# Two column halves for the weighted-sum and final PSUM accumulators, with per-head final matmuls and a reordered PE and ACT schedule

A Trainium2 kernel in raw Bass, reviewed for correctness before it was run.

## The reference

~~~python
import numpy as np
import jax
import jax.numpy as jnp
def _softmax(x, axis=-1):
    return jax.nn.softmax(x, axis=axis)
def _gelu(x):
    return jax.nn.gelu(x, approximate=True)
def _silu(x):
    return jax.nn.silu(x)
def _sigmoid(x):
    return jax.nn.sigmoid(x)
def _layernorm(x, axis=-1, eps=1e-5):
    m = jnp.mean(x, axis=axis, keepdims=True)
    v = jnp.var(x, axis=axis, keepdims=True)
    return (x - m) / jnp.sqrt(v + eps)
def _scatter_add(tgt, idx, src, axis=0):
    return tgt.at[idx].add(src)
def _segment_sum(src, seg, n):
    return jax.ops.segment_sum(src, seg, n)
kernel_name = 'mk_adj_resnorm_d1_adj_64_1c9e1d'
def setup_inputs(seed: int = 0):
    np.random.seed(seed)
    _w = jnp.asarray
    def _rec_inputs():
        import jax
        import jax.numpy as jnp
        _gk = jax.random.key(seed)
        x = -0.0001071 + 1.001 * jax.random.normal(jax.random.fold_in(_gk, 1), (8, 3000, 64), jnp.float32)
        _w = (1.0 + jnp.arange(3000, dtype=jnp.float32)) ** -0.5
        _w = _w / _w.mean()
        _pij = jnp.clip(0.00133333 * _w[:, None] * _w[None, :], 0.0, 1.0)
        _a = jax.random.uniform(jax.random.fold_in(_gk, 2), (8, 3000, 3000)) < _pij
        _af = _a.astype(jnp.float32)
        adj = _af
        return x, adj
    x, adj = _rec_inputs()
    def _L0_gnn_setup():
        import jax, jax.numpy as jnp
        import numpy as np
        B, N, F = (2, 3000, 64)
        H, OUT, ATT = (4, 16, 16)
        DENSITY = 0.01
        key = jax.random.key(seed)
        ks = jax.random.split(key, 6)
        h = jax.random.normal(ks[0], (B, N, F), dtype=jnp.float32)
        a = (jax.random.uniform(ks[1], (B, N, N)) < DENSITY).astype(jnp.float32)
        glorot = lambda k, shape: jax.random.uniform(k, shape, jnp.float32, -1.0, 1.0) * jnp.sqrt(6.0 / (shape[-2] + shape[-1]))
        kernel = glorot(ks[2], (H, F, OUT))
        attention_kernel = glorot(ks[3], (H, F, ATT))
        attention_kernel_2 = glorot(ks[4], (H, F, ATT))
        bias = jax.random.normal(ks[5], (1, 1, H, OUT), dtype=jnp.float32) * 0.01
        return {'h': h, 'a': a, 'kernel': kernel, 'attention_kernel': attention_kernel, 'attention_kernel_2': attention_kernel_2, 'bias': bias}
    _L0_gnn_all = _L0_gnn_setup()
    _L0_gnn_in = {k: v for k, v in _L0_gnn_all.items() if k in ('kernel', 'attention_kernel', 'attention_kernel_2', 'bias', )}
    del _L0_gnn_all
    return {
        "x": x,
        "adj": adj,
        "L0_gnn_kernel": _L0_gnn_in["kernel"],
        "L0_gnn_attention_kernel": _L0_gnn_in["attention_kernel"],
        "L0_gnn_attention_kernel_2": _L0_gnn_in["attention_kernel_2"],
        "L0_gnn_bias": _L0_gnn_in["bias"],
    }
def reference(x, adj, L0_gnn_kernel, L0_gnn_attention_kernel, L0_gnn_attention_kernel_2, L0_gnn_bias):
    import jax
    import jax.numpy as jnp
    def _L0_gnn_ref(h, a, kernel, attention_kernel, attention_kernel_2, bias):
        import jax, jax.numpy as jnp
        import numpy as np
        B, N, F = (2, 3000, 64)
        H, OUT, ATT = (4, 16, 16)
        DENSITY = 0.01
        feats = jnp.einsum('bnf,hfo->bhno', h, kernel)
        f_self = jnp.einsum('bnf,hfd->hbnd', h, attention_kernel)
        f_other = jnp.einsum('bnf,hfd->hbdn', h, attention_kernel_2)
        a_h = a[None]
        scores = jnp.einsum('hbnd,hbdm->hbnm', f_self, f_other)
        masked = a_h * scores
        masked = jnp.where(masked >= 0, masked, 0.2 * masked)
        masked = masked / jnp.sqrt(jnp.float32(ATT))
        masked = masked + jnp.where(a_h == 0, jnp.float32(-1000000000.0), jnp.float32(0.0))
        attn = jax.nn.softmax(masked, axis=-1)
        attn = attn * jnp.where(a_h == 0, jnp.float32(0.0), jnp.float32(1.0))
        attn = jnp.transpose(attn, (1, 0, 2, 3))
        node_features = jnp.einsum('bhnm,bhmo->bhno', attn, feats)
        node_features = node_features + jnp.transpose(bias, (0, 2, 1, 3))
        node_features = jax.nn.relu(node_features)
        node_features = jnp.transpose(node_features, (0, 2, 1, 3))
        return node_features.reshape(-1, N, H * OUT)
    x = _layernorm(x + _L0_gnn_ref(x, adj, L0_gnn_kernel, L0_gnn_attention_kernel, L0_gnn_attention_kernel_2, L0_gnn_bias), axis=-1)
    return x
_drawn_inputs = setup_inputs
def setup_inputs(seed=0):
    import zlib
    import numpy as np
    out = dict(_drawn_inputs(seed))
    spreads = {}
    factors = {'L0_gnn_bias': 8.0}
    for name, (base, spread) in spreads.items():
        noise = np.random.default_rng([zlib.crc32(name.encode()), seed]).standard_normal(out[name].shape)
        drawn = base * np.exp(spread * noise) if base else spread * noise
        out[name] = jnp.asarray(drawn.astype(out[name].dtype))
    for name, factor in factors.items():
        out[name] = (out[name] * factor).astype(out[name].dtype)
    return out
~~~

## The kernel before

This version passed the check below.

~~~python
import concourse.bass as bass
from concourse import mybir
from contextlib import ExitStack
B, N, F = 8, 3000, 64
HEADS, OUT, ATT = 4, 16, 16
ROWS = 125
TILES = N // ROWS
PAIRS = TILES // 2
ALL_TILES = B * TILES
UNITS = ALL_TILES * HEADS
SPAN = 500
GROUPS = N // (2 * SPAN)
BLOCKS = 4
STEPS = TILES // BLOCKS
EXPS = 3
LAG = 3
POOL_COLS = 1700
COPIES = 4
PENALTY = 3.0e37
FLOOR = -1.0e30
SLOPE = 0.2
EPS = 1e-5
Q_PART = (0, 1, 2, 0, 1, 2, 0, 1)
K_PART = (0, 0, 0, 1, 1, 1, 2, 2)
VW = 32
def gat_kernel(nc, x, adj, w_feat, w_self, w_other, bias, out):
    fp32, bf16 = mybir.dt.float32, mybir.dt.bfloat16
    ALU, ACT, AX = mybir.AluOpType, mybir.ActivationFunctionType, mybir.AxisListType
    x_rows = x.rearrange("b n f -> (b n) f")
    adj_rows = adj.rearrange("b n m -> (b n) m")
    out_rows = out.rearrange("b n f -> (b n) f")
    qk_dram = nc.dram_tensor("qk_parts", [B, 2, HEADS, 3, ATT, N], bf16, kind="Internal").ap()
    v_dram = nc.dram_tensor("values", [B, HEADS, ROWS, TILES * VW], fp32, kind="Internal").ap()
    qk_rows = qk_dram.rearrange("b s h t d n -> (b s h t d) n")
    HEAD_ROWS = 3 * ATT
    ctx = ExitStack()
    with ctx:
        def sb(name, shape, dt=fp32):
            return ctx.enter_context(nc.sbuf_tensor(name, shape, dt))
        def sem(name):
            return ctx.enter_context(nc.semaphore(name))
        ident = sb("ident", [128, 128])
        stack = sb("stack", [128, VW])
        w_qk = sb("w_qk", [F, 2 * HEADS * ATT])
        w_v = sb("w_v", [F, HEADS * OUT])
        bias_rows = sb("bias_rows", [ROWS, HEADS * OUT])
        minus_half = sb("minus_half", [ROWS, 1])
        parts = sb("parts", [128, 2, 3, N], bf16)
        v_prep = sb("v_prep", [ROWS, HEADS, TILES, VW])
        k_sb = sb("k_sb", [128, HEADS, N], bf16)
        v_sb = sb("v_sb", [ROWS, HEADS, TILES, VW])
        q_sb = sb("q_sb", [128, 2, HEADS, ROWS], bf16)
        pen = sb("pen", [ROWS, 2, N])
        probs = sb("probs", [128, HEADS, N])
        relu = sb("relu", [ROWS, 2, POOL_COLS])
        rest = probs[:, 0, :]
        xT_odd = sb("xT_odd", [F, N])
        xT = [probs[0:F, 1, :], xT_odd[:, :]]
        x_all = [probs[0:ROWS, 2 + c, 0:TILES * F].rearrange("p (t f) -> p t f", t=TILES) for c in range(2)]
        probsT = sb("probsT", [ROWS, COPIES, BLOCKS * ROWS])
        group_max = sb("group_max", [ROWS, HEADS, GROUPS])
        row_max = sb("row_max", [ROWS, HEADS])
        neg_max = sb("neg_max", [ROWS, HEADS])
        shift = sb("shift", [ROWS, HEADS])
        sums = sb("sums", [128, 2, HEADS, ROWS])
        x_in = sb("x_in", [ROWS, 2, F])
        den = sb("den", [ROWS, 2, HEADS])
        attended = sb("attended", [ROWS, 2, F])
        pre = sb("pre", [ROWS, F])
        pre2 = sb("pre2", [ROWS, 2, F])
        bn = sb("bn", [ROWS, 2, 6])
        moments = sb("moments", [ROWS, 2, 2])
        spread = sb("spread", [ROWS, 2, 2])
        y_out = sb("y_out", [ROWS, 2, F])
        bank = [ctx.enter_context(nc.psum_tensor(f"bank{i}", [128, 2 if i < 2 else 1, 512], fp32))
                for i in range(6)]
        scores_ps = [bank[0], bank[1]]
        transposed_ps = [bank[2], bank[3]]
        sums_ps = bank[4]
        final_ps = bank[5]
        const_loaded = sem("const_loaded")
        const_made = sem("const_made")
        stack_made = sem("stack_made")
        x_all_loaded = [sem(f"x_all_loaded{c}") for c in range(2)]
        prep_xT = sem("prep_xT")
        prep_xT_copied = sem("prep_xT_copied")
        prep_qk = sem("prep_qk")
        prep_first = sem("prep_first")
        prep_rest = sem("prep_rest")
        prep_second = sem("prep_second")
        prep_third = sem("prep_third")
        prep_v = sem("prep_v")
        prep_v_copied = sem("prep_v_copied")
        parts_stored = [sem(f"parts_stored{c}") for c in range(2)]
        values_stored = sem("values_stored")
        k_loaded = [sem(f"k_loaded{h}") for h in range(HEADS)]
        v_loaded = [sem(f"v_loaded{h}") for h in range(HEADS)]
        q_loaded = [sem(f"q_loaded{j}") for j in range(2)]
        adj_loaded = [sem(f"adj_loaded{j}") for j in range(2)]
        x_loaded = [sem(f"x_loaded{j}") for j in range(2)]
        out_stored = [sem(f"out_stored{j}") for j in range(2)]
        pen_ready = sem("pen_ready")
        scores_ready = sem("scores_ready")
        masked_ready = sem("masked_ready")
        dve_small = sem("dve_small")
        shift_ready = sem("shift_ready")
        leaky_ready = sem("leaky_ready")
        relu_ready = sem("relu_ready")
        added_ready = sem("added_ready")
        exp_ready = sem("exp_ready")
        transposed_ready = sem("transposed_ready")
        copied_ready = sem("copied_ready")
        weighted_done = sem("weighted_done")
        sums_copied = sem("sums_copied")
        final_ready = sem("final_ready")
        den_step = sem("den_step")
        attended_ready = sem("attended_ready")
        bn_ready = sem("bn_ready")
        moments_ready = sem("moments_ready")
        out_step = sem("out_step")
        block = ctx.enter_context(nc.Block())
        def all_pairs(engine, body):
            body(0, 0, True)
            with engine.Fori(1, PAIRS) as p:
                body(0, p, False)
            with engine.Fori(1, B) as b:
                with engine.Fori(0, PAIRS) as p:
                    body(b, p, False)
        POOL_STEPS = 6
        OUT_START = 4 * POOL_STEPS
        ATTENDED_START = 1
        def all_graphs(engine, body):
            for c in range(2):
                body(c, c, c == 0)
            with engine.Fori(1, B // 2) as q:
                for c in range(2):
                    body(2 * q + c, c, False)
        def group(g):
            return slice(2 * g * SPAN, 2 * (g + 1) * SPAN)
        def alone(engine, semaphore, value):
            engine.wait_ge(const_made, 5)
            engine.wait_ge(semaphore, value)
        @block.sync
        def _(sp):
            sp.dma_start(w_qk[:, 0:64].rearrange("f (h d) -> f h d", h=HEADS),
                         w_self.rearrange("h f d -> f h d")).then_inc(const_loaded, 16)
            sp.dma_start(w_qk[:, 64:128].rearrange("f (h d) -> f h d", h=HEADS),
                         w_other.rearrange("h f d -> f h d")).then_inc(const_loaded, 16)
            sp.dma_start(w_v[:, :].rearrange("f (h d) -> f h d", h=HEADS),
                         w_feat.rearrange("h f d -> f h d")).then_inc(const_loaded, 16)
            sp.dma_start(bias_rows[:, :],
                         bias.rearrange("a b h o -> (a b) (h o)").broadcast_to([ROWS, HEADS * OUT])
                         ).then_inc(const_loaded, 16)
            def load_graph(b, c, first):
                if not (isinstance(b, int) and b < 2):
                    sp.wait_ge(prep_xT, (b - 1) * STEPS)
                sp.dma_start(x_all[c], x_rows[bass.ds(b * N, N), :].rearrange("(t p) f -> p t f", p=ROWS)
                             ).then_inc(x_all_loaded[c], 16)
            def store_graph(b, c, first):
                for t, done in ((0, prep_first), (1, prep_second), (2, prep_third)):
                    sp.wait_ge(done, (b + 1) * STEPS)
                    for side in range(2):
                        sp.dma_start(qk_dram.rearrange("b s h t d n -> (b s) h t d n")
                                     [bass.ds(2 * b + side, 1), :, t, :, :].rearrange("a h d n -> (a h) d n"),
                                     parts[64 * side:64 * side + 64, c, t, :]).then_inc(parts_stored[c], 16)
                sp.wait_ge(prep_v_copied, (b + 1) * 3)
                sp.dma_start(v_dram.rearrange("b h p c -> (b h) p c")[bass.ds(b * HEADS, HEADS), :, :]
                             .rearrange("h p c -> p h c"),
                             v_prep[:, :, :, :].rearrange("p h t c -> p h (t c)")).then_inc(values_stored, 16)
            def load_adj(b, p, j, first):
                i = b * TILES + 2 * p + j
                if not first:
                    sp.wait_ge(masked_ready, (i - 1) * (HEADS * GROUPS))
                for lo, hi in ((0, 112), (112, ROWS)):
                    sp.dma_start(pen[lo:hi, j, :], adj_rows[bass.ds(i * ROWS + lo, hi - lo), :]
                                 ).then_inc(adj_loaded[j], 16)
            load_graph(0, 0, True)
            load_graph(1, 1, True)
            for j in range(2):
                load_adj(0, 0, j, True)
            store_graph(0, 0, True)
            load_graph(2, 0, False)
            store_graph(1, 1, False)
            load_graph(3, 1, False)
            with sp.Fori(1, B // 2 - 1) as q:
                for c in range(2):
                    store_graph(2 * q + c, c, False)
                    load_graph(2 * q + c + 2, c, False)
            store_graph(B - 2, 0, False)
            sp.wait_ge(parts_stored[0], B // 2 * 6 * 16)
            sp.wait_ge(values_stored, (B - 1) * 16)
            def load_q(b, p, j):
                for lo, rows in ((0, 3 * ATT), (3 * ATT, 3 * ATT), (6 * ATT, 2 * ATT)):
                    sp.dma_start(q_sb[lo:lo + rows, j, :, :],
                                 qk_rows[bass.ds(b * (2 * HEADS * HEAD_ROWS), HEADS * HEAD_ROWS),
                                         bass.ds((2 * p + j) * ROWS, ROWS)]
                                 .rearrange("(h r) n -> r h n", h=HEADS)[0:rows, :, :]
                                 ).then_inc(q_loaded[j], 16)
            def load_k(b, first):
                for h in range(HEADS):
                    if not first:
                        sp.wait_ge(scores_ready, b * (TILES * HEADS * GROUPS) - (HEADS - 1 - h) * GROUPS)
                    for g in range(8):
                        sp.dma_start(k_sb[g * ATT:(g + 1) * ATT, h, :],
                                     qk_rows[bass.ds(b * (2 * HEADS * HEAD_ROWS)
                                                     + ((HEADS + h) * 3 + K_PART[g]) * ATT, ATT), :]
                                     ).then_inc(k_loaded[h], 16)
            def load_v(b, first):
                for h in range(HEADS):
                    if not first:
                        sp.wait_ge(weighted_done, b * (TILES * HEADS * STEPS) - (HEADS - 1 - h) * STEPS)
                    sp.dma_start(v_sb[:, h, :, :].rearrange("p t c -> p (t c)"),
                                 v_dram.rearrange("b h p c -> (b h p) c")
                                 [bass.ds((b * HEADS + h) * ROWS, ROWS), :]).then_inc(v_loaded[h], 16)
            def load_first_pair(b, first):
                if not first:
                    load_adj(b, 0, 0, False)
                load_q(b, 0, 0)
                load_k(b, first)
                if not first:
                    load_adj(b, 0, 1, False)
                load_q(b, 0, 1)
                load_v(b, first)
            def load_pairs(b):
                with sp.Fori(1, PAIRS) as p:
                    for j in range(2):
                        load_adj(b, p, j, False)
                        load_q(b, p, j)
            load_first_pair(0, True)
            store_graph(B - 1, 1, False)
            sp.wait_ge(parts_stored[1], B // 2 * 6 * 16)
            sp.wait_ge(values_stored, B * 16)
            load_pairs(0)
            with sp.Fori(1, B) as b:
                load_first_pair(b, False)
                load_pairs(b)
        @block.gpsimd
        def _(pool):
            pool.memset(ident[:, :], 0.0).then_inc(const_made, 1)
            pool.memset(minus_half[:, :], -0.5).then_inc(const_made, 1)
            pool.memset(v_prep[:, :, :, :], 0.0).then_inc(const_made, 1)
            pool.wait_ge(const_made, 3)
            pool.memset(v_prep[:, :, :, OUT:OUT + 1], 1.0).then_inc(const_made, 1)
            pool.affine_select(out=ident[:, :], in_=ident[:, :], compare_op=ALU.not_equal, fill=1.0,
                               base=0, pattern=[[-1, 128]], channel_multiplier=1).then_inc(const_made, 1)
            pool.wait_ge(const_loaded, 64)
            pool.sem_inc(out_step, OUT_START)
            for j in range(2):
                pool.dma_start(x_in[:, j, :], x_rows[j * ROWS:(j + 1) * ROWS, :]).then_inc(x_loaded[j], 16)
            def penalty(i, j, rounds):
                alone(pool, adj_loaded[j], rounds * 32)
                pool.tensor_scalar(pen[:, j, :], pen[:, j, :], -1.0, PENALTY, ALU.add, ALU.mult
                                   ).then_inc(pen_ready, 1)
            def add_relu(v, h):
                pool.wait_ge(relu_ready, v + 1)
                pool.tensor_tensor(probs[0:ROWS, h, 0:POOL_COLS], probs[0:ROWS, h, 0:POOL_COLS],
                                   relu[:, h % 2, :], ALU.add).then_inc(added_ready, 1)
            def residual(i, j, rounds, more):
                base = OUT_START + i * POOL_STEPS
                pool.wait_ge(attended_ready, i + 1 + ATTENDED_START)
                pool.wait_ge(out_step, base)
                pool.tensor_tensor(pre[:, :], attended[:, j, :], bias_rows[:, :], ALU.add).then_inc(out_step, 1)
                alone(pool, out_step, base + 1)
                pool.tensor_scalar(pre[:, :], pre[:, :], 0.0, None, ALU.max).then_inc(out_step, 1)
                pool.wait_ge(out_step, base + 2)
                pool.wait_ge(x_loaded[j], rounds * 16)
                pool.tensor_tensor(pre2[:, j, :], pre[:, :], x_in[:, j, :], ALU.add).then_inc(out_step, 1)
                pool.wait_ge(out_step, base + 3)
                if more:
                    pool.dma_start(x_in[:, j, :], x_rows[bass.ds((i + 2) * ROWS, ROWS), :]
                                   ).then_inc(x_loaded[j], 16)
            def normalised(i, j, rounds, first):
                base = OUT_START + i * POOL_STEPS
                alone(pool, moments_ready, i + 1)
                pool.tensor_scalar(spread[:, j, 0:1], moments[:, j, 1:2], EPS, None, ALU.add
                                   ).then_inc(out_step, 1)
                pool.wait_ge(out_step, base + 4)
                pool.tensor_tensor(spread[:, j, 1:2], spread[:, j, 0:1], minus_half[:, :], ALU.pow
                                   ).then_inc(out_step, 1)
                alone(pool, out_step, base + 5)
                if not first:
                    alone(pool, out_stored[j], (rounds - 1) * 16)
                pool.tensor_scalar(y_out[:, j, :], pre2[:, j, :], moments[:, j, 0:1], spread[:, j, 1:2],
                                   ALU.subtract, ALU.mult).then_inc(out_step, 1)
                pool.wait_ge(out_step, base + 6)
                pool.dma_start(out_rows[bass.ds(i * ROWS, ROWS), :], y_out[:, j, :]
                               ).then_inc(out_stored[j], 16)
            penalty(0, 0, 1)
            def pair(p, begin, end):
                for j in range(2):
                    i = 2 * p + j
                    for h in range(HEADS):
                        if not (begin and i == 0 and h == 0):
                            add_relu(i * HEADS + h - 1, (h - 1) % HEADS)
                        if h == 0 and not (begin and i < 3):
                            normalised(i - 3, 1 - j, p - 1 + j, begin and i < 5)
                        if h == 1 and not (end and j == 1):
                            penalty(i + 1, 1 - j, p + 1 + j)
                        if h == 2 and not (begin and i < 2):
                            residual(i - 2, j, p, True)
            pair(0, True, False)
            pair(1, True, False)
            pair(2, True, False)
            with pool.Fori(3, ALL_TILES // 2 - 1) as p:
                pair(p, False, False)
            pair(ALL_TILES // 2 - 1, False, True)
            add_relu(UNITS - 1, HEADS - 1)
            normalised(ALL_TILES - 3, 1, ALL_TILES // 2 - 1, False)
            for j in range(2):
                residual(ALL_TILES - 2 + j, j, ALL_TILES // 2, False)
                normalised(ALL_TILES - 2 + j, j, ALL_TILES // 2, False)
            for j in range(2):
                pool.wait_ge(out_stored[j], ALL_TILES // 2 * 16)
        @block.scalar
        def _(act):
            def project_graph(b, c, first):
                for s in range(STEPS):
                    act.wait_ge(prep_xT, b * STEPS + s + 1)
                    if s == 0 and not (isinstance(b, int) and b < 2):
                        act.wait_ge(prep_v, (b - 1) * 3)
                        act.wait_ge(prep_qk, (b - 1) * STEPS)
                    act.activation(xT[c][:, s * SPAN:(s + 1) * SPAN], bank[2 + s % 2][0:F, 0, 0:SPAN],
                                   ACT.Copy).then_inc(prep_xT_copied, 1)
                if not (isinstance(b, int) and b < 2):
                    act.wait_ge(parts_stored[c], (b - c) * (3 * 16))
                for s in range(STEPS + 1):
                    if s < STEPS:
                        act.wait_ge(prep_qk, b * STEPS + s + 1)
                        act.activation(parts[:, c, 0, s * SPAN:(s + 1) * SPAN],
                                       bank[s % 2][:, (s // 2) % 2, 0:SPAN], ACT.Copy).then_inc(prep_first, 1)
                    if s > 0:
                        act.wait_ge(prep_rest, b * STEPS + s)
                        act.activation(parts[:, c, 1, (s - 1) * SPAN:s * SPAN],
                                       rest[:, (s - 1) * SPAN:s * SPAN], ACT.Copy).then_inc(prep_second, 1)
            all_graphs(act, project_graph)
            def copy_step(v, hv, s):
                n = v * STEPS + s
                act.wait_ge(transposed_ready, n + 1)
                if not (isinstance(n, int) and n < COPIES):
                    act.wait_ge(weighted_done, n - COPIES + 1)
                act.activation(probsT[:, (2 * hv + s) % COPIES, :],
                               transposed_ps[s % 2][0:ROWS, 0, 0:BLOCKS * ROWS],
                               ACT.Copy).then_inc(copied_ready, 1)
            def exps(v, h, g):
                cols = slice(g * (N // EXPS), (g + 1) * (N // EXPS))
                if g == 0:
                    act.wait_ge(shift_ready, v + 1)
                    act.wait_ge(leaky_ready, v + 1)
                    act.wait_ge(added_ready, v + 1)
                act.activation(probs[0:ROWS, h, cols], probs[0:ROWS, h, cols], ACT.Exp,
                               bias=shift[:, h:h + 1], scale=SLOPE / ATT ** 0.5).then_inc(exp_ready, 1)
            def copy_sums(v, h, i, j, wait):
                act.wait_ge(weighted_done, (v + 1) * STEPS)
                if wait:
                    act.wait_ge(final_ready, i - 1)
                act.activation(sums[:, 1 - j, h, :], sums_ps[:, 0, 0:ROWS], ACT.Copy).then_inc(sums_copied, 1)
            ORDER = "CSECCECCEC"
            def position(u, i, j, h, wait, begin, end):
                n = u if begin else LAG + 2
                e = c = 0
                for what in ORDER:
                    if what == "C":
                        if n >= LAG and end < LAG:
                            copy_step(u - LAG, (h - LAG) % HEADS, c)
                        c += 1
                    elif what == "S":
                        if n >= LAG + 1:
                            copy_sums(u - LAG - 1, h, i, j, wait)
                    else:
                        if n >= LAG - 1 and end < LAG - 1:
                            exps(u - LAG + 1, (h - LAG + 1) % HEADS, e)
                        e += 1
            def pair(b, p, first):
                for j in range(2):
                    i = b * TILES + 2 * p + j
                    for h in range(HEADS):
                        position(i * HEADS + h, i, j, h, not first, first, -1)
            all_pairs(act, pair)
            for n in range(LAG + 1):
                position(UNITS + n, ALL_TILES, 0, n, True, False, n)
        @block.vector
        def _(dve):
            dve.wait_ge(const_made, 5)
            for g in range(4):
                dve.tensor_copy(stack[32 * g:32 * g + 32, :], ident[32 * g:32 * g + 32, 32 * g:32 * g + 32]
                                ).then_inc(stack_made, 1)
            def project_graph(b, c, first):
                for s in range(STEPS + 1):
                    if s < STEPS:
                        cols = slice(s * SPAN, (s + 1) * SPAN)
                        dve.wait_ge(prep_first, b * STEPS + s + 1)
                        dve.tensor_tensor(rest[:, cols], bank[s % 2][:, (s // 2) % 2, 0:SPAN],
                                          parts[:, c, 0, cols], ALU.subtract).then_inc(prep_rest, 1)
                    if s > 0:
                        cols = slice((s - 1) * SPAN, s * SPAN)
                        dve.wait_ge(prep_second, b * STEPS + s)
                        dve.tensor_tensor(parts[:, c, 2, cols], rest[:, cols], parts[:, c, 1, cols],
                                          ALU.subtract).then_inc(prep_third, 1)
                if not first:
                    dve.wait_ge(values_stored, b * 16)
                for s in range(3):
                    dve.wait_ge(prep_v, b * 3 + s + 1)
                    dve.tensor_copy(
                        v_prep[:, :, 8 * s:8 * s + 8, 0:OUT],
                        bank[4 + s % 2][0:ROWS, 0, :].rearrange("p (t h o) -> p h t o", t=8, h=HEADS)
                    ).then_inc(prep_v_copied, 1)
            all_graphs(dve, project_graph)
            dve.sem_inc(attended_ready, ATTENDED_START)
            def masked(u, i, j, h, g, start):
                if g == 0 and h == 0:
                    dve.wait_ge(pen_ready, i + 1)
                if not start:
                    dve.wait_ge(transposed_ready, (u - HEADS) * STEPS + 2 * g + 2)
                alone(dve, scores_ready, u * GROUPS + g + 1)
                dve.tensor_tensor_reduce(
                    out=probs[0:ROWS, h, group(g)].rearrange("p (a c) -> p a c", a=2),
                    in0=scores_ps[(h * GROUPS + g) % 2][0:ROWS, :, 0:SPAN],
                    in1=pen[:, j, group(g)].rearrange("p (a c) -> p a c", a=2),
                    scale=1.0, scalar=FLOOR, op0=ALU.add, op1=ALU.max,
                    accum_out=group_max[:, h, g:g + 1]).then_inc(masked_ready, 1)
            def leaky(h, lo, hi):
                return dve.scalar_tensor_tensor(
                    out=probs[0:ROWS, h, lo:hi], in0=probs[0:ROWS, h, lo:hi], scalar=1.0 / SLOPE,
                    in1=probs[0:ROWS, h, lo:hi], op0=ALU.mult, op1=ALU.max)
            def last_leaky(v, h):
                dve.wait_ge(masked_ready, (v + 1) * GROUPS)
                leaky(h, POOL_COLS, N).then_inc(leaky_ready, 1)
                dve.reduce_max(row_max[:, h:h + 1], group_max[:, h, :], AX.X).then_inc(dve_small, 1)
            def negate(v, h):
                dve.wait_ge(dve_small, 2 * v + 1)
                dve.tensor_scalar(neg_max[:, h:h + 1], row_max[:, h:h + 1], -1.0 / ATT ** 0.5, None,
                                  ALU.mult).then_inc(dve_small, 1)
            def row_shift(v, h, start):
                dve.wait_ge(dve_small, 2 * v + 2)
                if not start:
                    dve.wait_ge(exp_ready, (v - HEADS + 1) * EXPS)
                dve.scalar_tensor_tensor(out=shift[:, h:h + 1], in0=neg_max[:, h:h + 1], scalar=SLOPE,
                                         in1=neg_max[:, h:h + 1], op0=ALU.mult, op1=ALU.min
                                         ).then_inc(shift_ready, 1)
            def unit(u, i, j, h, start):
                before = not (start and h == 0)
                v, hv = u - 1, (h - 1) % HEADS
                masked(u, i, j, h, 0, start)
                if before:
                    last_leaky(v, hv)
                masked(u, i, j, h, 1, start)
                if before:
                    negate(v, hv)
                masked(u, i, j, h, 2, start)
                if before:
                    row_shift(v, hv, isinstance(v, int) and v < HEADS)
                if not (isinstance(u, int) and u < 2):
                    dve.wait_ge(added_ready, u - 1)
                dve.wait_ge(masked_ready, u * GROUPS + 2)
                dve.tensor_scalar(relu[:, h % 2, :], probs[0:ROWS, h, 0:POOL_COLS], 0.0,
                                  1.0 / SLOPE - 1.0, ALU.max, ALU.mult).then_inc(relu_ready, 1)
            def normalise(i, j, first):
                dve.wait_ge(final_ready, i + 2)
                if not first:
                    dve.wait_ge(out_step, OUT_START + (i - 2) * POOL_STEPS + 1)
                dve.tensor_scalar(den[:, j, :], final_ps[0:ROWS, 0, 0:HEADS * VW]
                                  .rearrange("p (h c) -> p h c", h=HEADS)[:, :, OUT], 1e-30, None, ALU.max
                                  ).then_inc(den_step, 1)
                dve.wait_ge(den_step, 2 * i + 1)
                dve.reciprocal(den[:, j, :], den[:, j, :]).then_inc(den_step, 1)
                dve.wait_ge(den_step, 2 * i + 2)
                dve.tensor_tensor(
                    attended[:, j, :].rearrange("p (h o) -> p h o", h=HEADS),
                    final_ps[0:ROWS, 0, 0:HEADS * VW].rearrange("p (h c) -> p h c", h=HEADS)[:, :, 0:OUT],
                    den[:, j, :].unsqueeze(2).broadcast_to([ROWS, HEADS, OUT]), ALU.mult
                ).then_inc(attended_ready, 1)
            def statistics(i, j):
                dve.wait_ge(out_step, OUT_START + i * POOL_STEPS + 3)
                dve.bn_stats(bn[:, j, :], pre2[:, j, :]).then_inc(bn_ready, 1)
                alone(dve, bn_ready, i + 1)
                dve.bn_aggr(moments[:, j, :], bn[:, j, :]).then_inc(moments_ready, 1)
            def pair(b, p, first):
                for j in range(2):
                    i = b * TILES + 2 * p + j
                    for h in range(HEADS):
                        unit(i * HEADS + h, i, j, h, first and j == 0)
                        if h == 0 and not first:
                            normalise(i - 2, j, False)
                        if h == HEADS - 1 and not first:
                            statistics(i - 2, j)
            all_pairs(dve, pair)
            last_leaky(UNITS - 1, HEADS - 1)
            negate(UNITS - 1, HEADS - 1)
            row_shift(UNITS - 1, HEADS - 1, False)
            for j in range(2):
                normalise(ALL_TILES - 2 + j, j, False)
                statistics(ALL_TILES - 2 + j, j)
        @block.tensor
        def _(pe):
            pe.wait_ge(const_made, 5)
            pe.wait_ge(const_loaded, 64)
            def project_graph(b, c, first):
                alone(pe, x_all_loaded[c], (b - c) * 8 + 16)
                for s in range(STEPS):
                    if not (first and s < 2):
                        alone(pe, prep_xT_copied, b * STEPS + s - 1)
                    for t in range(BLOCKS):
                        last = pe.transpose(bank[2 + s % 2][0:F, 0, t * ROWS:(t + 1) * ROWS],
                                            x_all[c][:, s * BLOCKS + t, :], ident[0:ROWS, 0:ROWS])
                    last.then_inc(prep_xT, 1)
                for s in range(STEPS):
                    pe.wait_ge(prep_xT_copied, b * STEPS + s + 1)
                    if not (first and s < 4):
                        pe.wait_ge(prep_rest, b * STEPS + s - 3)
                        pe.wait_ge(prep_first, b * STEPS + s - 3)
                    pe.matmul(bank[s % 2][:, (s // 2) % 2, 0:SPAN], w_qk[:, :],
                              xT[c][:, s * SPAN:(s + 1) * SPAN], start=True, stop=True).then_inc(prep_qk, 1)
                for s in range(3):
                    if not (first and s < 2):
                        pe.wait_ge(prep_v_copied, b * 3 + s - 1)
                    for t in range(8):
                        last = pe.matmul(bank[4 + s % 2][0:ROWS, 0, t * 64:(t + 1) * 64],
                                         xT[c][:, (8 * s + t) * ROWS:(8 * s + t + 1) * ROWS], w_v[:, :],
                                         start=True, stop=True)
                    last.then_inc(prep_v, 1)
            all_graphs(pe, project_graph)
            pe.wait_ge(prep_v_copied, B * 3)
            pe.wait_ge(prep_rest, B * STEPS)
            pe.wait_ge(stack_made, 4)
            pe.sem_inc(final_ready, 1)
            def scores(u, j, h, g, b, start):
                n = u * GROUPS + g
                if g == 0:
                    pe.wait_ge(k_loaded[h], (b + 1) * (8 * 16))
                if not (start and n < 2):
                    pe.wait_ge(masked_ready, n - 1)
                for c in range(2):
                    lo = (2 * g + c) * SPAN
                    last = pe.matmul(scores_ps[(h * GROUPS + g) % 2][0:ROWS, c, 0:SPAN],
                                     q_sb[:, j, h, :], k_sb[:, h, lo:lo + SPAN], start=True, stop=True)
                last.then_inc(scores_ready, 1)
            def transposes(v, h, s):
                n = v * STEPS + s
                if s * EXPS % STEPS == 0:
                    pe.wait_ge(exp_ready, v * EXPS + s * EXPS // STEPS + 1)
                if not (isinstance(n, int) and n < 2):
                    pe.wait_ge(copied_ready, n - 1)
                for c in range(BLOCKS):
                    m = (s * BLOCKS + c) * ROWS
                    last = pe.transpose(transposed_ps[s % 2][0:ROWS, 0, c * ROWS:(c + 1) * ROWS],
                                        probs[0:ROWS, h, m:m + ROWS], ident[0:ROWS, 0:ROWS])
                last.then_inc(transposed_ready, 1)
            def weighted(v, h, s, b):
                n = v * STEPS + s
                if s == 0:
                    if b is not None:
                        pe.wait_ge(v_loaded[h], (b + 1) * 16)
                    if not (isinstance(v, int) and v < 1):
                        pe.wait_ge(sums_copied, v)
                pe.wait_ge(copied_ready, n + 1)
                buf = (2 * h + s) % COPIES
                for c in range(BLOCKS):
                    last = pe.matmul(sums_ps[32 * c:32 * c + VW, 0, 0:ROWS], v_sb[:, h, s * BLOCKS + c, :],
                                     probsT[:, buf, c * ROWS:(c + 1) * ROWS],
                                     start=(s == 0), stop=(s == STEPS - 1), tile_position=(0, 32 * c))
                last.then_inc(weighted_done, 1)
            def final(i, j, first):
                pe.wait_ge(sums_copied, (i + 1) * HEADS)
                if not first:
                    pe.wait_ge(attended_ready, i + ATTENDED_START)
                for h in range(HEADS):
                    last = pe.matmul(final_ps[0:ROWS, 0, h * VW:(h + 1) * VW], sums[:, j, h, :], stack[:, :],
                                     start=True, stop=True)
                last.then_inc(final_ready, 1)
            ORDER = "TWSTWTWSTWTWSTW"
            def interleaved(u, tile, j, h, b, b_values, start, finals):
                v, hv = u - LAG, (h - LAG) % HEADS
                lagged = not (start and h < LAG)
                g = t = 0
                w = -1
                for what in ORDER:
                    if what == "S":
                        scores(u, j, h, g, b, start and h == 0)
                        if h == 0 and g == 0 and finals:
                            final(tile - 2, j, False)
                        g += 1
                    elif what == "T":
                        if lagged:
                            transposes(v, hv, t)
                        t += 1
                    else:
                        if lagged and w >= 0:
                            weighted(v, hv, w, b_values)
                        elif lagged and not (start and h == LAG):
                            weighted(v - 1, (hv - 1) % HEADS, STEPS - 1, b_values)
                        w += 1
            def trailing(v, h):
                for s in range(STEPS):
                    transposes(v, h, s)
                    if s > 0:
                        weighted(v, h, s - 1, None)
                    else:
                        weighted(v - 1, (h - 1) % HEADS, STEPS - 1, None)
            def pair(b, p, first):
                for j in range(2):
                    i = b * TILES + 2 * p + j
                    start = first and j == 0
                    pe.wait_ge(q_loaded[j], (b * PAIRS + p + 1) * (3 * 16))
                    for h in range(HEADS):
                        u = i * HEADS + h
                        interleaved(u, i, j, h, b, b if h >= LAG or j == 1 else None, start, not first)
            all_pairs(pe, pair)
            final(ALL_TILES - 2, 0, False)
            for v in range(UNITS - LAG, UNITS):
                trailing(v, v % HEADS)
            weighted(UNITS - 1, HEADS - 1, STEPS - 1, None)
            final(ALL_TILES - 1, 1, False)
_INS = ["x", "adj", "L0_gnn_kernel", "L0_gnn_attention_kernel", "L0_gnn_attention_kernel_2", "L0_gnn_bias"]
def kernel(**inputs):
    import numpy as _np
    import concourse.bacc as _bacc
    from concourse import mybir as _mybir
    from concourse.bass_utils import run_bass_kernel_spmd as _run
    nc = _bacc.Bacc("TRN2", target_bir_lowering=False, num_devices=1)
    arrays, args = {}, []
    for name in _INS:
        a = _np.ascontiguousarray(inputs[name])
        arrays[f"in_{name}"] = a
        args.append(nc.dram_tensor(f"in_{name}", a.shape, _mybir.dt.from_np(a.dtype), kind="ExternalInput").ap())
    out = nc.dram_tensor("out_0", (B, N, F), _mybir.dt.from_np(_np.dtype("float32")), kind="ExternalOutput").ap()
    gat_kernel(nc, *args, out)
    r = _run(nc, [arrays], core_ids=[0])
    return r.results[0]["out_0"]
~~~

## The change

The change takes the evacuation of the weighted sums and of the final transposed sums off the TensorE critical path. `sums_ps` and `final_ps` each get two column ranges, chosen by head parity and by tile parity, so the next unit or tile can start while the previous one is still being read. The `final` step is spread as one matmul per head over the four units of the following tile. The PE and ACT order strings are rearranged so that scores are issued earlier and the sums copy sits later in the ACT stream.

~~~diff
--- before.py
+++ after.py
@@ -21,8 +21,9 @@
 SLOPE = 0.2
 EPS = 1e-5
 Q_PART = (0, 1, 2, 0, 1, 2, 0, 1)
 K_PART = (0, 0, 0, 1, 1, 1, 2, 2)
+SUMS_COL = (0, 128)
 VW = 32
 def gat_kernel(nc, x, adj, w_feat, w_self, w_other, bias, out):
     fp32, bf16 = mybir.dt.float32, mybir.dt.bfloat16
     ALU, ACT, AX = mybir.AluOpType, mybir.ActivationFunctionType, mybir.AxisListType
@@ -352,10 +353,10 @@
             def copy_sums(v, h, i, j, wait):
                 act.wait_ge(weighted_done, (v + 1) * STEPS)
                 if wait:
                     act.wait_ge(final_ready, i - 1)
-                act.activation(sums[:, 1 - j, h, :], sums_ps[:, 0, 0:ROWS], ACT.Copy).then_inc(sums_copied, 1)
-            ORDER = "CSECCECCEC"
+                act.activation(sums[:, 1 - j, h, :], sums_ps[:, 0, SUMS_COL[h % 2]:SUMS_COL[h % 2] + ROWS], ACT.Copy).then_inc(sums_copied, 1)
+            ORDER = "CECCECSCEC"
             def position(u, i, j, h, wait, begin, end):
                 n = u if begin else LAG + 2
                 e = c = 0
                 for what in ORDER:
@@ -457,17 +458,17 @@
             def normalise(i, j, first):
                 dve.wait_ge(final_ready, i + 2)
                 if not first:
                     dve.wait_ge(out_step, OUT_START + (i - 2) * POOL_STEPS + 1)
-                dve.tensor_scalar(den[:, j, :], final_ps[0:ROWS, 0, 0:HEADS * VW]
+                dve.tensor_scalar(den[:, j, :], final_ps[0:ROWS, 0, j * HEADS * VW:(j + 1) * HEADS * VW]
                                   .rearrange("p (h c) -> p h c", h=HEADS)[:, :, OUT], 1e-30, None, ALU.max
                                   ).then_inc(den_step, 1)
                 dve.wait_ge(den_step, 2 * i + 1)
                 dve.reciprocal(den[:, j, :], den[:, j, :]).then_inc(den_step, 1)
                 dve.wait_ge(den_step, 2 * i + 2)
                 dve.tensor_tensor(
                     attended[:, j, :].rearrange("p (h o) -> p h o", h=HEADS),
-                    final_ps[0:ROWS, 0, 0:HEADS * VW].rearrange("p (h c) -> p h c", h=HEADS)[:, :, 0:OUT],
+                    final_ps[0:ROWS, 0, j * HEADS * VW:(j + 1) * HEADS * VW].rearrange("p (h c) -> p h c", h=HEADS)[:, :, 0:OUT],
                     den[:, j, :].unsqueeze(2).broadcast_to([ROWS, HEADS, OUT]), ALU.mult
                 ).then_inc(attended_ready, 1)
             def statistics(i, j):
                 dve.wait_ge(out_step, OUT_START + i * POOL_STEPS + 3)
@@ -549,41 +550,42 @@
                 n = v * STEPS + s
                 if s == 0:
                     if b is not None:
                         pe.wait_ge(v_loaded[h], (b + 1) * 16)
-                    if not (isinstance(v, int) and v < 1):
-                        pe.wait_ge(sums_copied, v)
+                    if not (isinstance(v, int) and v < 2):
+                        pe.wait_ge(sums_copied, v - 1)
                 pe.wait_ge(copied_ready, n + 1)
                 buf = (2 * h + s) % COPIES
                 for c in range(BLOCKS):
-                    last = pe.matmul(sums_ps[32 * c:32 * c + VW, 0, 0:ROWS], v_sb[:, h, s * BLOCKS + c, :],
+                    last = pe.matmul(sums_ps[32 * c:32 * c + VW, 0, SUMS_COL[h % 2]:SUMS_COL[h % 2] + ROWS], v_sb[:, h, s * BLOCKS + c, :],
                                      probsT[:, buf, c * ROWS:(c + 1) * ROWS],
                                      start=(s == 0), stop=(s == STEPS - 1), tile_position=(0, 32 * c))
                 last.then_inc(weighted_done, 1)
-            def final(i, j, first):
-                pe.wait_ge(sums_copied, (i + 1) * HEADS)
-                if not first:
-                    pe.wait_ge(attended_ready, i + ATTENDED_START)
-                for h in range(HEADS):
-                    last = pe.matmul(final_ps[0:ROWS, 0, h * VW:(h + 1) * VW], sums[:, j, h, :], stack[:, :],
-                                     start=True, stop=True)
-                last.then_inc(final_ready, 1)
-            ORDER = "TWSTWTWSTWTWSTW"
+            def final(i, j, h, v, wait):
+                pe.wait_ge(sums_copied, v + 1)
+                if h == 0 and wait:
+                    pe.wait_ge(attended_ready, i - 1 + ATTENDED_START)
+                done = pe.matmul(final_ps[0:ROWS, 0, (j * HEADS + h) * VW:(j * HEADS + h + 1) * VW],
+                                 sums[:, j, h, :], stack[:, :], start=True, stop=True)
+                if h == HEADS - 1:
+                    done.then_inc(final_ready, 1)
+            ORDER = "TSWTWTSWTWTSWTFW"
             def interleaved(u, tile, j, h, b, b_values, start, finals):
                 v, hv = u - LAG, (h - LAG) % HEADS
                 lagged = not (start and h < LAG)
                 g = t = 0
                 w = -1
                 for what in ORDER:
                     if what == "S":
                         scores(u, j, h, g, b, start and h == 0)
-                        if h == 0 and g == 0 and finals:
-                            final(tile - 2, j, False)
                         g += 1
                     elif what == "T":
                         if lagged:
                             transposes(v, hv, t)
                         t += 1
+                    elif what == "F":
+                        if not start:
+                            final(tile - 1, 1 - j, h, u - HEADS, finals)
                     else:
                         if lagged and w >= 0:
                             weighted(v, hv, w, b_values)
                         elif lagged and not (start and h == LAG):
@@ -604,13 +606,13 @@
                     for h in range(HEADS):
                         u = i * HEADS + h
                         interleaved(u, i, j, h, b, b if h >= LAG or j == 1 else None, start, not first)
             all_pairs(pe, pair)
-            final(ALL_TILES - 2, 0, False)
             for v in range(UNITS - LAG, UNITS):
                 trailing(v, v % HEADS)
             weighted(UNITS - 1, HEADS - 1, STEPS - 1, None)
-            final(ALL_TILES - 1, 1, False)
+            for h in range(HEADS):
+                final(ALL_TILES - 1, 1, h, UNITS - HEADS + h, True)
 _INS = ["x", "adj", "L0_gnn_kernel", "L0_gnn_attention_kernel", "L0_gnn_attention_kernel_2", "L0_gnn_bias"]
 def kernel(**inputs):
     import numpy as _np
     import concourse.bacc as _bacc
~~~

## The check

The check is the build for the chip, then a run in the instruction-level simulator with its race detector on. The run must end, and the outputs must be finite and agree with the reference within bounds. The ways it can end:

A. it passes
B. a data race: two accesses to the same memory (SBUF, PSUM or DRAM) that nothing orders, a PSUM bank conflict among them
C. a semaphore race: a wait that different increments can meet, or an increment or clear that is not ordered with a wait and can change what the wait sees
D. deadlock or hang: instructions wait on each other for ever, whether the build finds the cycle, the simulator stops, or the run times out
E. NaN or inf turns up in an output or on the way
F. wrong values: finite, but they differ from the reference by more than the check allows
G. a read of memory that was never written or still holds another tile's data, or an access out of bounds
H. the build refuses the kernel: no space, an operand or instruction that the hardware rules do not allow, or a check of the builder such as low-precision accumulation
I. the chip stops the program with an error

## The review, before the run

**`sums_ps` (bank[4]), least trusted.** PE writes it in `weighted` and ACT reads it in `copy_sums`. Previously `pe.wait_ge(sums_copied, v)` kept all of unit v's writes behind the copy of unit v-1. Now `pe.wait_ge(sums_copied, v - 1)` only guarantees that unit v-2 was copied.

The bytes are disjoint: columns 0:125 and 128:253. The tensor is `[128, 1, 512]` fp32, however, so it is exactly one 2 KiB bank, and both halves use all four partition quadrants. The Trainium skill's page "PSUM — Partial Sum Buffer" says a TensorE write and a ScalarE read collide per bank and quadrant, even at disjoint columns. Ordering must therefore hold per bank.

Does anything else order them? With v = u-3, one unit runs as follows:
- PE: T0 S0 W(v-1,5) T1 W0 T2 S1 W1 T3 W2 T4 S2 W3 T5 F W4.
- ACT: C0 E0 C1 C2 E1 C3, `copy_sums(v-1)`, C4 E2 C5.

The edges are:
- W0 and W1 precede T3 on PE. C3 waits for T3, so those two finish before the copy.
- W4 waits `copied_ready` ≥ 6v+5, which comes from C4 behind the copy, so it is safe.
- W3 waits only 6v+4, the increment of C3, and the copy is the next ACT instruction after C3. The copy waits `weighted_done` ≥ 6v, which is W(v-1,5). Neither waits for the other.
- W2 needs only C2 and is unordered with the copy too.

The same increment of C3 can release W3 on PE while ACT starts its copy, so real overlap is likely, and it recurs in nearly every unit. The first case is unit 1's W2/W3 against the copy of unit 0.

**`final_ps` (bank[5]).** PE writes it in `final` and DVE reads it in `normalise`. The wait is now `attended_ready ≥ i - 1 + ATTENDED_START`, so final(i) can run while DVE reads tile i-1 from the other half. At tile t, DVE runs normalise(t-2) after masking unit 4t. PE issues final(t-1, h=0) in unit 4t after S2, W3 and T5. No semaphore orders the two. This is a second pair on one bank and the same quadrants.

All eight banks are in use (2+2+1+1+1+1), so neither second half had a bank of its own.

**Checked and found safe:**
- Byte reuse in `sums_ps`: `v - 1` copies cover unit v-2, and `SUMS_COL[h % 2]` agrees with unit parity in writer and reader.
- Byte reuse in `final_ps`: at head 0, `i - 1 + 1` means tiles 0..i-2 are normalised, which covers the tile that last used half j.
- Accumulation bits: W(v-1,5) precedes W(v,0) on PE, so `start` never cuts an open group. It clears bits, not data.
- `sums` in SBUF: `final_ready ≥ i - 1` covers final(i-3), and `final` waits `sums_copied ≥ v + 1` for its own head.
- Counts: `final_ready` still rises once per tile, at head 3. Tile 0 is finished during tile 1, tile ALL_TILES-2 in the last loop tile, and the last tile in the epilogue.
- Deadlock: F needs the copy in the same ACT position, which needs C3, hence T3 and W(v-1,5), all earlier on PE. S0 before W(v-1,5) needs masked(u-1,1), which needs earlier scores and transposes. `load_k` needs only earlier scores.
- Semaphores: each changed wait has a single incrementing engine and a rising count.
- Bounds and numerics: column 253 or 256 of 512; values and arithmetic order are unchanged.

At byte granularity everything is ordered. The verdict rests on bank granularity, where both new double buffers lack an edge. The least trusted place is W3 against `copy_sums`.

Chances: A 15%, B 77%, C 2%, D 2%, E 0.5%, F 1%, G 1%, H 1%, I 0.5%.

Forecast: B.

## The result

The version failed with a data race.

~~~text
PsumBankConflict: PSUM bank conflict (core 0): Activation READ(bank4) and the earlier PE WRITE(bank4) both use PSUM bank 6, partitions 0-31, and nothing orders them: the earlier instruction is PE instruction #533 and engine Activation is only synchronized with PE instructions through #532. Two engines may not access one 2048-byte PSUM bank within the same 32-partition quadrant at the same time, reads included and whether or not their bytes overlap (here partitions 0-31 on PE and 0-127 on Activation): the bank is one single-ported RAM per partition and the hardware does not arbitrate. On trn2 the NEFF runs to completion and NRT reports TRAINIUM_NC_ERROR_TYPE_PSUM_COLLISION (NRT_EXEC_COMPLETED_WITH_ERR, code 1004), a colliding read can return corrupted data and a colliding Activation or DVE write is mostly dropped; measured for every pairing of a PE write, an Activation read or write and a DVE read or write in one block, clean across quadrants and across banks. Order the two with a semaphore wait, or put them on different banks. (neuron-cc's scheduler fences such pairs, in a pass concourse does not run; Tile serializes the accesses to each PSUM bank.)
Prior Instruction I-4262 :  PE Matmult wait:S[copied_ready]>=9 out=[dt.float32@bank4_set+128:[[512, 32], [1, 125]]] in=[dt.float32@probsT_set:[[2000, 125], [1, 125]], dt.float32@v_sb_set+1024:[[3072, 125], [1, 32]]] start_tensor_calc=False stop_tensor_calc=False tile_size=(128, 32) tile_position=(0, 0) 
Current Instruction I-1342 : ACT Activation wait:S[weighted_done]>=6 out=[dt.float32@sums_set:[[1000, 128], [1, 125]]] in=[dt.float32@bank4_set:[[512, 128], [1, 125]], 0, 1, 0] func=ActivationFunctionType.Copy  update:S[sums_copied]++1
~~~

## The repair

A later version passed the same check. Against the failing version:

~~~diff
--- before.py
+++ after.py
@@ -22,7 +22,6 @@
 EPS = 1e-5
 Q_PART = (0, 1, 2, 0, 1, 2, 0, 1)
 K_PART = (0, 0, 0, 1, 1, 1, 2, 2)
-SUMS_COL = (0, 128)
 VW = 32
 def gat_kernel(nc, x, adj, w_feat, w_self, w_other, bias, out):
     fp32, bf16 = mybir.dt.float32, mybir.dt.bfloat16
@@ -354,8 +353,8 @@
                 act.wait_ge(weighted_done, (v + 1) * STEPS)
                 if wait:
                     act.wait_ge(final_ready, i - 1)
-                act.activation(sums[:, 1 - j, h, :], sums_ps[:, 0, SUMS_COL[h % 2]:SUMS_COL[h % 2] + ROWS], ACT.Copy).then_inc(sums_copied, 1)
-            ORDER = "CECCECSCEC"
+                act.activation(sums[:, 1 - j, h, :], sums_ps[:, 0, 0:ROWS], ACT.Copy).then_inc(sums_copied, 1)
+            ORDER = "CSECCECCEC"
             def position(u, i, j, h, wait, begin, end):
                 n = u if begin else LAG + 2
                 e = c = 0
@@ -459,7 +458,7 @@
                 dve.wait_ge(final_ready, i + 2)
                 if not first:
                     dve.wait_ge(out_step, OUT_START + (i - 2) * POOL_STEPS + 1)
-                dve.tensor_scalar(den[:, j, :], final_ps[0:ROWS, 0, j * HEADS * VW:(j + 1) * HEADS * VW]
+                dve.tensor_scalar(den[:, j, :], final_ps[0:ROWS, 0, 0:HEADS * VW]
                                   .rearrange("p (h c) -> p h c", h=HEADS)[:, :, OUT], 1e-30, None, ALU.max
                                   ).then_inc(den_step, 1)
                 dve.wait_ge(den_step, 2 * i + 1)
@@ -467,7 +466,7 @@
                 dve.wait_ge(den_step, 2 * i + 2)
                 dve.tensor_tensor(
                     attended[:, j, :].rearrange("p (h o) -> p h o", h=HEADS),
-                    final_ps[0:ROWS, 0, j * HEADS * VW:(j + 1) * HEADS * VW].rearrange("p (h c) -> p h c", h=HEADS)[:, :, 0:OUT],
+                    final_ps[0:ROWS, 0, 0:HEADS * VW].rearrange("p (h c) -> p h c", h=HEADS)[:, :, 0:OUT],
                     den[:, j, :].unsqueeze(2).broadcast_to([ROWS, HEADS, OUT]), ALU.mult
                 ).then_inc(attended_ready, 1)
             def statistics(i, j):
@@ -551,20 +550,20 @@
                 if s == 0:
                     if b is not None:
                         pe.wait_ge(v_loaded[h], (b + 1) * 16)
-                    if not (isinstance(v, int) and v < 2):
-                        pe.wait_ge(sums_copied, v - 1)
+                    if not (isinstance(v, int) and v < 1):
+                        pe.wait_ge(sums_copied, v)
                 pe.wait_ge(copied_ready, n + 1)
                 buf = (2 * h + s) % COPIES
                 for c in range(BLOCKS):
-                    last = pe.matmul(sums_ps[32 * c:32 * c + VW, 0, SUMS_COL[h % 2]:SUMS_COL[h % 2] + ROWS], v_sb[:, h, s * BLOCKS + c, :],
+                    last = pe.matmul(sums_ps[32 * c:32 * c + VW, 0, 0:ROWS], v_sb[:, h, s * BLOCKS + c, :],
                                      probsT[:, buf, c * ROWS:(c + 1) * ROWS],
                                      start=(s == 0), stop=(s == STEPS - 1), tile_position=(0, 32 * c))
                 last.then_inc(weighted_done, 1)
             def final(i, j, h, v, wait):
                 pe.wait_ge(sums_copied, v + 1)
                 if h == 0 and wait:
-                    pe.wait_ge(attended_ready, i - 1 + ATTENDED_START)
-                done = pe.matmul(final_ps[0:ROWS, 0, (j * HEADS + h) * VW:(j * HEADS + h + 1) * VW],
+                    pe.wait_ge(attended_ready, i + ATTENDED_START)
+                done = pe.matmul(final_ps[0:ROWS, 0, h * VW:(h + 1) * VW],
                                  sums[:, j, h, :], stack[:, :], start=True, stop=True)
                 if h == HEADS - 1:
                     done.then_inc(final_ready, 1)
@@ -583,8 +582,9 @@
                             transposes(v, hv, t)
                         t += 1
                     elif what == "F":
-                        if not start:
-                            final(tile - 1, 1 - j, h, u - HEADS, finals)
+                        if h > 0 and not start:
+                            for k in ((h - 1,) if h < HEADS - 1 else (h - 1, h)):
+                                final(tile - 1, 1 - j, k, u - HEADS - h + k, True)
                     else:
                         if lagged and w >= 0:
                             weighted(v, hv, w, b_values)
~~~

## Which parts matter

Each of these was run through the same check:

- the repair without its part at lines 25 to 25 (from `SUMS_COL = (0, 128)`) of the failing version: passed the check
- only the part of the repair at lines 554 to 555 (from `if not (isinstance(v, int) and v < 2):`) of the failing version: deadlocked ("DeadlockException: Deadlock detected! / simulate(): machine quiescent with 9 timeline(s) still parked — deadlock: /   core 0 I-1335: parked on SemWait { wait: SyncWait { sync_type: semaphore, id: 142, ant_name: Some("transposed_ready"), wait_mode: sem_ge_imm, wait_value: Some(9), wait_reg: None }, receive_overhead_ns: 4 }")
- the repair without its part at lines 462 to 470 (from `dve.tensor_scalar(den[:, j, :], final_ps[0:ROWS, 0, j * HEADS * VW:(j `) of the failing version: produced NaN or inf ("NonfiniteError: bn has 244 nonfinite elements, 32.53333333333333%")
- the repair without its part at lines 566 to 587 (from `pe.wait_ge(attended_ready, i - 1 + ATTENDED_START)`) of the failing version: failed with a data race ("PsumBankConflict: PSUM bank conflict (core 0): DVE READ(bank5) and the earlier PE WRITE(bank5) both use PSUM bank 7, partitions 0-31, and nothing orders them: the earlier instruction is PE instruction #771 and engine DVE is only synchronized with PE instructions through #762. Two engines may not access one 2048-byte PSUM bank within the same 32-partition quadrant at the same time, reads included and whether or not their bytes overlap (here partitions 0-124 on PE and 0-124 on DVE): the bank is one single-ported RAM per partition and the hardware does not ")
- only the part of the repair at lines 357 to 358 (from `act.activation(sums[:, 1 - j, h, :], sums_ps[:, 0, SUMS_COL[h % 2]:SUM`) of the failing version: failed with a data race, as before
- only the part of the repair at lines 462 to 470 (from `dve.tensor_scalar(den[:, j, :], final_ps[0:ROWS, 0, j * HEADS * VW:(j `) of the failing version: failed with a data race, as before

## Why

**The fault.** `sums_ps` is `bank[4]`, declared `[128, 1, 512]` fp32, so it is one 2 KiB PSUM bank. The change placed two column ranges in it with `SUMS_COL = (0, 128)`. It then relaxed the PE wait from `pe.wait_ge(sums_copied, v)` to `pe.wait_ge(sums_copied, v - 1)`. Unit v may now be written while unit v-1 is still being copied. The bytes are disjoint, but the bank and quadrants are shared.

**How the message arises.** The prior instruction waits `copied_ready>=9`. The wait is `n + 1`, so n = 8, which is unit 1, step 2. Its output is `bank4_set+128`, the odd half, at `tile_position=(0, 0)`: the first of the four matmuls of that step. The current instruction waits `weighted_done>=6`, which is `copy_sums` of unit 0, reading the even half.

PE's order string `"TSWTWTSWTWTSWTFW"` puts transposes step 3 directly before weighted step 2. ACT's string `"CECCECSCEC"` puts the sums copy directly after copy step 3. Copy step 3 waits for transposes step 3, so ACT knows PE through the last of those transposes. That fits #532, with #533 the next matmul. Steps 0 and 1 lie before that point on PE. Steps 2 and 3 do not, and need only copy steps 2 and 3, which precede the sums copy.

**The second conflict.** `final_ps` has the same flaw. PE's wait became `attended_ready` at `i - 1 + ATTENDED_START`, so DVE may still be reading tile i-1 when final(i) writes. The repair without lines 566 to 587 raced on bank5, PE write against DVE read. The gap from #762 to #771 fits four matmuls of weighted step 3, four transposes of step 5 and then the `final` matmul, if each counts as one. The message does not name the instructions.

**The repair for `sums_ps`.** Two parts must go together.
- Lines 554 to 555 restore `sums_copied` ≥ v.
- Lines 357 to 358 move the copy back to second place, `"CSECCECCEC"`, and read columns `0:ROWS`, which match the writer's columns that the repair restores too.

The first part alone deadlocked. In code order PE has weighted step 0 of unit 1, then transposes step 2. ACT has copy step 2, then the copy of unit 0's sums. PE's step 0 waits for that sums copy. ACT is parked earlier, at copy step 2, on `transposed_ready` 9, which PE can only give after step 0. The second part alone still raced, because PE's wait was still one unit short.

**The repair for `final_ps`.** Lines 566 to 587 restore `i + ATTENDED_START`, write one column range and issue the matmuls from head 1 on. Lines 462 to 470 make DVE read that same range. They are a matching address change, not the ordering. Without them DVE reads, for odd tiles, columns that `final` no longer writes, and the run stopped with nonfinite `bn`. A likely route, not shown, is stale projection values from `prep_v` divided by the 1e-30 clamp.

Removing the definition `SUMS_COL = (0, 128)` has no effect, since the repaired code no longer uses it; the repair without that part passed.

This is a cure. Semaphores again order the engines' accesses to both banks, and the double buffering is given up.

**Not settled.** The addresses, wait and slot in lines 566 to 587 were run only as one part. Whether moving `final` from head 0 to head 1 is needed for correctness is therefore unknown. Keeping the two `SUMS_COL` ranges together with the restored wait and early copy should also be free of the bank4 conflict (not run).

## On a chip

Yes, whenever the accesses overlap in time: the Trainium skill's page "PSUM — Partial Sum Buffer" reports that a TensorE write and a ScalarE or VectorE read of one bank and quadrant raise `PSUM_COLLISION` (status 1004), even at disjoint columns. Colliding reads mostly return wrong data, so `sums` or `den` and `attended` could be corrupted. No chip run of this kernel is shown.

## The review in hindsight

The forecast and the cause were right. The step that decided it was to stop at "The bytes are disjoint" and ask again at the size of a bank, from the shape `[128, 1, 512]`. The two order strings were then written out as one schedule and each weighted step was compared with the copy. "The first case is unit 1's W2/W3 against the copy of unit 0" is the pair in the message.

The review also found the `final_ps` pair, "No semaphore orders the two", which the run without lines 566 to 587 confirmed.

One point is of emphasis, not an error. The least trusted place was given as W3 against the copy, because both can start once copy step 3 is done. The checker named W2, the first write after the last PE instruction that ACT is synchronised with, which the review also named but ranked behind W3. Asking which PE instruction follows the last one ACT has synchronised with (transposes step 3) would have put W2 first.

## What to carry to other kernels

When a change splits a PSUM buffer into column ranges to double-buffer it, check whether both ranges sit in one 2 KiB bank and share a quadrant; if they do, semaphores must still order every PE write against every read of that bank. Find the last instruction the reader is synchronised with on PE, and look at the very next write to that bank. When such a wait is tightened again, check that the copy it waits for is not queued behind work that needs later PE instructions: restoring the wait alone deadlocked here.
